# Cross-attention, gated grouped self-attention and a top-two mixture of experts

A Trainium2 kernel in raw Bass, and a series of changes to it. Each change is traced through the code, then its result is given.

`build_program` runs four phases in turn: `project_queries`, `cross_attention`, `gated_attention` and `experts`. Each phase enters its own buffers and semaphores on a stack and gives each engine that it uses its own program inside one `nc.Block()`. SP loads from HBM, TensorE transposes and multiplies into PSUM banks, ScalarE and VectorE read those banks, and GpSimd works on SBUF only, for example on the low parts of operands split into F32R pairs. The loops are `Fori` loops over groups of 512 tokens, over the batches and over pairs of experts. Counting semaphores order the engines against each other, and many of them receive a starting credit, `ONE` or `TWO`, which the thresholds of their waits include.

## The inputs

The reference program's inputs, by name, type and shape:

~~~text
x: float32 [32, 64, 256]
ctx_1024: float32 [32, 1601, 256]
fside_1x16xSxS2_0: float32 [1, 16, 64, 1601]
L0_xattn_wq: float32 [256, 16, 16]
L0_xattn_bq: float32 [16, 16]
L0_xattn_wk: float32 [256, 16, 16]
L0_xattn_bk: float32 [16, 16]
L0_xattn_wv: float32 [256, 16, 16]
L0_xattn_bv: float32 [16, 16]
L0_xattn_wo: float32 [16, 16, 256]
L0_xattn_bo: float32 [256]
L0_attn_Wq: float32 [256, 2048]
L0_attn_Wk: float32 [256, 256]
L0_attn_Wv: float32 [256, 256]
L0_attn_Wg: float32 [256, 96]
L0_attn_Wo: float32 [2048, 256]
L0_ffn_W_router: float32 [256, 8]
L0_ffn_b_router: float32 [8]
L0_ffn_W1: float32 [8, 256, 1024]
L0_ffn_b1: float32 [8, 1024]
L0_ffn_W2: float32 [8, 1024, 256]
L0_ffn_b2: float32 [8, 256]
~~~

## The kernel

This version passes the check below. Parts that the changes do not touch are left out, as marked.

~~~python
from contextlib import ExitStack
import numpy as np
import concourse.bass as bass
from concourse import mybir
F32 = mybir.dt.float32
F32R = mybir.dt.float32r
ALU = mybir.AluOpType
ACT = mybir.ActivationFunctionType
AX = mybir.AxisListType
P = 128
B, LQ, D = 32, 64, 256
S = 1601
TOK = B * LQ
NT = TOK // P
KC = D // P
H, HD = 16, 16
HG = P // HD
NPAIR = H // 2
QH, NQ = 4, H // 4
SP = S + 1
COLS = [(0, 402), (402, 400), (802, 400), (1202, 400)]
HALVES = [(0, 802), (802, S)]
NCOL = len(COLS)
ST = -(-S // P)
LAST = S - (ST - 1) * P
TB = -(-ST // 2)
PIECES = 2 * NCOL
NEAR = {0: [2, 3], 1: [4], 2: [5], 3: [6, 7]}
FAR = {5: [0], 6: [1]}
EXP_AT = {1: (0, 0), 2: (0, 1), 4: (1, 0), 5: (1, 1)}
K_SLOT = 3
C_SLOTS = [0, 2, 4, 6]
SECOND_AT = HALVES[1][0] // P // 2
SUMS_AT, FOLD_AT, CT_AT = 1, 4, 5
GT = 4
GTOK = GT * P
NG = TOK // GTOK
EPS = 1e-5
LOWEST = -3.0e38
NH, KV, DH = 32, 4, 64
GH = NH // KV
QC = NH * DH // P
CH = GH // 2
GB = GTOK // LQ
UNITS = GT * KV
AHEAD, RING = 3, 4
NP = QC + KV + GB // 2 + 1
NPR = [-(-NP // 2), NP // 2]
MASKED = -1.0e30
NE, FF = 8, 1024
FC = FF // P
UT = 2
UTOK = UT * P
EU = NT // UT
UPB = FC // 2
Y_STEPS, Y_READ = 2, 1
def rows_of(t):
    return P if t < ST - 1 else LAST
def stand(eng, passed):
    eng.sem_inc(passed, 1)
def layer_norm(dve, nc, x_of, step, stats, mv, std, xn, chain, std_ready, passed):
# ... lines 62 to 69 left out
    dve.wait_ge(chain, at + 2 * GT)
    nc.vector.tensor_scalar(std[:, :], mv[:, :, 1], EPS, None, ALU.add).then_inc(chain, 1)
    dve.wait_ge(std_ready, step + 1)
    nc.vector.reciprocal(std[:, :], std[:, :]).then_inc(chain, 1)
# ... lines 74 to 78 left out
LN_STEPS = 2 * GT + 2
def layer_norm_root(act, nc, step, std, chain, std_ready):
    act.wait_ge(chain, step * LN_STEPS + 2 * GT + 1)
    nc.scalar.activation(std[:, :], std[:, :], ACT.Sqrt).then_inc(std_ready, 1)
def project_queries(nc, dram, keep):
    with ExitStack() as ctx:
        sb = lambda name, shape: ctx.enter_context(nc.sbuf_tensor(name, shape, F32))
        sem = lambda name: ctx.enter_context(nc.semaphore(name))
        wq = sb("wq", [P, KC, D])
        bq = sb("bq", [P, KC])
        stats, mv, std = sb("q_stats", [P, GT, 6]), sb("q_mv", [P, GT, 2]), sb("q_std", [P, GT])
        xn = sb("q_xn", [P, GT, D])
        xnT = sb("q_xnT", [P, KC, GTOK])
        turned = [ctx.enter_context(nc.psum_tensor(f"q_turned{k}", [P, GTOK], F32)) for k in range(KC)]
        proj = [ctx.enter_context(nc.psum_tensor(f"q_proj{c}", [P, GTOK], F32)) for c in range(KC)]
        loaded, chain, std_ready, normed = sem("q_loaded"), sem("q_chain"), sem("q_std_ready"), sem("q_normed")
        xT_filled, xT_kept = sem("q_xT_filled"), sem("q_xT_kept")
        q_filled, q_kept = sem("q_filled"), sem("q_kept")
        passed = sem("q_passed")
        x_all = sb("q_x", [P, NT, D])
        QT, ident = keep["heads"], keep["ident"]
        block = ctx.enter_context(nc.Block())
        @block.sync
        def _(sp):
            sp.dma_start(x_all[:, :, :], dram["x"].rearrange("(t p) d -> p t d", p=P)).then_inc(loaded, 16)
            sp.dma_start(ident[:, :], dram["ident"]).then_inc(loaded, 16)
            sp.dma_start(wq[:, :, :], dram["wq"].rearrange("(k p) n -> p k n", p=P)).then_inc(loaded, 16)
            sp.dma_start(bq[:, :], dram["bq"]).then_inc(loaded, 16)
            sp.dma_start(keep["headmask"][:, :], dram["headmask"]).then_inc(loaded, 16)
        @block.vector
        def _(dve):
            dve.wait_ge(loaded, 80)
            with dve.Fori(0, NG) as g:
                dve.wait_ge(xT_filled, KC * g)
                layer_norm(dve, nc, lambda j: x_all[:, bass.ds(g * GT + j, 1), :].rearrange("p a d -> p (a d)"),
                           g, stats, mv, std, xn, chain, std_ready, passed).then_inc(normed, 1)
                for c in range(KC):
                    dve.wait_ge(q_filled, KC * g + c + 1)
                    nc.vector.tensor_scalar(QT[:, c, bass.ds(g * GTOK, GTOK)], proj[c][:, :], bq[:, c:c + 1],
                                            float(HD) ** -0.5, ALU.add, ALU.mult).then_inc(q_kept, 1)
        @block.scalar
        def _(act):
            with act.Fori(0, NG) as g:
                layer_norm_root(act, nc, g, std, chain, std_ready)
                for k in range(KC):
                    act.wait_ge(xT_filled, KC * g + k + 1)
                    act.wait_ge(q_filled, KC * g)
                    nc.scalar.copy(xnT[:, k, :], turned[k][:, :]).then_inc(xT_kept, 1)
        @block.tensor
        def _(pe):
            pe.wait_ge(loaded, 80)
            with pe.Fori(0, NG) as g:
                pe.wait_ge(normed, g + 1)
                for k in range(KC):
                    pe.wait_ge(xT_kept, KC * g)
                    for j in range(GT):
                        last = nc.tensor.transpose(turned[k][:, j * P:(j + 1) * P], xn[:, j, k * P:(k + 1) * P], ident[:, :])
                    last.then_inc(xT_filled, 1)
                pe.wait_ge(xT_kept, KC * (g + 1))
                for c in range(KC):
                    pe.wait_ge(q_kept, KC * g)
                    for k in range(KC):
                        last = nc.tensor.matmul(proj[c][:, :], wq[:, k, c * P:(c + 1) * P], xnT[:, k, :],
                                                start=(k == 0), stop=(k == KC - 1))
                    last.then_inc(q_filled, 1)
def cross_attention(nc, dram, keep):
    with ExitStack() as ctx:
        sb = lambda name, shape, dt=F32: ctx.enter_context(nc.sbuf_tensor(name, shape, dt))
        bank = lambda name: ctx.enter_context(nc.psum_tensor(name, [P, 512], F32))
        sem = lambda name: ctx.enter_context(nc.semaphore(name))
        pair = lambda name, shape: [sb(name + part, shape, F32R) for part in ("_high", "_low")]
        raw_w = sb("raw_w", [P, KC, D])
        wk, wv = pair("wk", [P, KC, D]), pair("wv", [P, KC, D])
# ... lines 152 to 156 left out
        KT = pair("KT", [P, KC, SP])
        V = sb("V", [P, ST, NQ, 2, QH * HD], F32R)
        raw_q = sb("raw_q", [P, QH, LQ])
        QB = [pair(f"QB{r}", [P, QH, LQ]) for r in range(2)]
        probs = [sb(f"probs{r}", [P, 2, S]) for r in range(2)]
        PT = [pair(f"PT{r}", [P, 2, QH * LQ]) for r in range(2)]
# ... lines 163 to 190 left out
        ONE, TWO = 1, 2
# ... lines 192 to 202 left out
        def after(b, a):
            return (b, a + 1) if a + 1 < NQ else (b + 1, 0)
# ... lines 205 to 209 left out
        def _(sp):
            sp.dma_start(raw_w[:, :, :], dram["wk"].rearrange("(k p) n -> p k n", p=P)).then_inc(wk_loaded, 16)
            def load_context(b):
                for k in range(KC):
                    for half in range(2):
                        i = 2 * k + half
                        sp.wait_ge(c_ready, 4 * b + i - 1 + TWO)
                        sp.dma_start(raw_c[half][:, :], dram["ctxT"][bass.ds(b, 1), k, :, half * (SP // 2):(half + 1) * (SP // 2)]
                                     .rearrange("a p s -> p (a s)")).then_inc(c_loaded[half], 16)
            sp.sem_inc(c_ready, TWO)
            load_context(0)
            sp.wait_ge(w_step, 2)
            sp.dma_start(raw_w[:, :, :], dram["wv"].rearrange("(k p) n -> p k n", p=P)).then_inc(wv_loaded, 16)
            sp.dma_start(bk[:, :], dram["bk"]).then_inc(loaded, 16)
            sp.dma_start(bv[:, :], dram["bv"]).then_inc(loaded, 16)
            sp.dma_start(fold[:, :, :], dram["fold"]).then_inc(loaded, 16)
            sp.dma_start(bias[:, :, :], dram["bias"].rearrange("r p s -> p r s")).then_inc(loaded, 16)
            with sp.Fori(1, B) as b:
                load_context(b)
        @block.gpsimd
        def _(pool):
            def context_low(b):
                for i in range(2 * KC):
                    k, half = i // 2, i % 2
                    cols = slice(half * (SP // 2), (half + 1) * (SP // 2))
                    pool.wait_ge(c_high, 2 * KC * b + i + 1)
                    nc.gpsimd.tensor_tensor(cT[1][:, k, cols], raw_c[half][:, :], cT[0][:, k, cols].bitcast(F32),
                                            ALU.subtract).then_inc(c_ready, 1)
            def spread_q(b, a, again=True):
                r, u = a % 2, unit(b, a)
                mask = headmask[:, :].rearrange("p (h q) -> p h q", h=HG)[:, r * QH:(r + 1) * QH, :]
                q = heads[:, a // 2:a // 2 + 1, bass.ds(b * LQ, LQ)].to_broadcast([P, QH, LQ])
                if again:
                    pool.wait_ge(s_filled, PIECES * (u - 1))
                    pool.wait_ge(qb_ready, u)
                    stand(pool, passed)
                elif a:
                    pool.wait_ge(qb_ready, u)
                nc.gpsimd.tensor_tensor(QB[r][0][:, :, :], q, mask, ALU.mult).then_inc(q_high, 1)
                nc.gpsimd.tensor_tensor(raw_q[:, :, :], q, mask, ALU.mult).then_inc(q_raw, 1)
                pool.wait_ge(q_high, u + 1)
                pool.wait_ge(q_raw, u + 1)
                nc.gpsimd.tensor_tensor(QB[r][1][:, :, :], raw_q[:, :, :], QB[r][0][:, :, :].bitcast(F32),
                                        ALU.subtract).then_inc(qb_ready, 1)
            context_low(0)
            spread_q(0, 0, again=False)
            spread_q(0, 1, again=False)
            with pool.Fori(0, B - 1) as b:
                spread_q(b, 2)
                context_low(b + 1)
                spread_q(b, 3)
                spread_q(b + 1, 0)
                spread_q(b + 1, 1)
            spread_q(B - 1, 2)
            spread_q(B - 1, 3)
        @block.tensor
        def _(pe):
# ... lines 267 to 370 left out
            for j in range(NCOL):
                project_k(0, 0, j)
            pe.wait_ge(loaded, 64)
            for m in range(PIECES):
                piece(0, 0, m)
# ... lines 376 to 394 left out
        def _(act):
            def context_high(b, i):
                k, half = i // 2, i % 2
                cols = slice(half * (SP // 2), (half + 1) * (SP // 2))
                act.wait_ge(v_filled, TB * b + ONE)
                act.wait_ge(c_loaded[half], 32 * b + 16 * k + 16)
                nc.scalar.copy(cT[0][:, k, cols], raw_c[half][:, :]).then_inc(c_high, 1)
            def keep_k(b, c, j):
                at, n = COLS[j]
                act.wait_ge(k_filled, k_before(b, c, j) + 1)
                nc.scalar.activation(KT[0][:, c, at:at + n], proj_bank[k_bank(c, j)][:, 0:n], ACT.Identity,
                                     bias=bk[:, c:c + 1]).then_inc(k_high, 1)
            def keep_v(b, f):
                act.wait_ge(v_filled, TB * b + f + 1 + ONE)
# ... lines 409 to 411 left out
            def exponentials(b, a, i, half):
                u, r = unit(b, a), a % 2
                at, to = HALVES[half]
                act.wait_ge(max_ready, 2 * u + i + 1)
                if i == 0 and half == 0:
                    act.wait_ge(sums_taken, u - 1 + TWO)
                nc.scalar.activation(probs[r][:, i, at:to], probs[r][:, i, at:to], ACT.Exp, bias=neg_max[r][:, i:i + 1],
                                     accum_out=total[r][:, i, half:half + 1]).then_inc(exp_done, 1)
# ... lines 420 to 426 left out
            def keep_product(b, a):
                u = unit(b, a)
                r, before = turn_of(b, a, TB - 1)
                act.wait_ge(t_used[r], before + 1 + ONE)
                act.wait_ge(folded, u - 1 + TWO)
                nc.scalar.copy(raw_out[a % 2][:, :, :], out_bank[a % 2][:, 0:D].rearrange("p (h q) -> p h q", h=QH))\
                    .then_inc(out_read, 1)
            def step(b, a, before=None, near=True, far=True, fill=True):
                for f in range(TB):
                    if f + 1 < TB:
                        keep_turned(b, a, f + 1)
                    elif near:
                        keep_turned(*after(b, a), 0)
                    if f == 0 and before is not None:
                        keep_product(*before)
                    if near and f in EXP_AT:
                        exponentials(*after(b, a), *EXP_AT[f])
                    if fill and a == 0 and f in C_SLOTS:
                        context_high(b + 1, C_SLOTS.index(f))
                    if fill and a == 1 and 0 <= f - K_SLOT < NCOL:
                        keep_k(b + 1, 0, f - K_SLOT)
                    if fill and a == NQ - 1:
                        keep_v(b + 1, f)
                        if f < NCOL:
                            keep_k(b + 1, 1, f)
            act.sem_inc(v_filled, ONE)
            act.sem_inc(sums_taken, TWO)
            act.sem_inc(folded, TWO)
            for r in range(2):
                act.sem_inc(t_used[r], ONE)
            for i in range(2 * KC):
                context_high(0, i)
            act.wait_ge(loaded, 64)
            for j in range(NCOL):
                keep_k(0, 0, j)
# ... lines 462 to 478 left out
        def _(dve):
            def keep_k(b, c, j):
                at, n = COLS[j]
                dve.wait_ge(k_high, k_before(b, c, j) + 1)
                nc.vector.scalar_tensor_tensor(KT[1][:, c, at:at + n], proj_bank[k_bank(c, j)][:, 0:n], bk[:, c:c + 1],
                                               KT[0][:, c, at:at + n].bitcast(F32), ALU.add, ALU.subtract).then_inc(k_kept, 1)
            def keep_v(b, f):
                dve.wait_ge(v_high, TB * b + f + 1)
# ... lines 487 to 490 left out
            def logits(b, a, m):
# ... lines 492 to 497 left out
                nc.vector.tensor_tensor_reduce(probs[r][:, i, at:at + n], score_bank[m % 2][:, 0:n],
                                               bias[:, 2 * a + i, at:at + n], 1.0, LOWEST,
                                               ALU.add, ALU.max, top[r][:, i, j:j + 1]).then_inc(s_read, 1)
                if j == NCOL - 1:
                    dve.wait_ge(s_read, PIECES * u + m + 1 + TWO)
# ... lines 503 to 510 left out
            def invert_sums(b, a):
                u, r = unit(b, a), a % 2
                dve.wait_ge(exp_done, 4 * u + 4)
                nc.vector.tensor_tensor(inverse[r][:, :], total[r][:, :, 0], total[r][:, :, 1], ALU.add).then_inc(sums_taken, 1)
                dve.wait_ge(sums_taken, u + 1 + TWO)
                nc.vector.reciprocal(inverse[r][:, :], inverse[r][:, :]).then_inc(sums_step, 1)
# ... lines 517 to 523 left out
            def keep_heads(b):
                dve.wait_ge(ct_turned, b + 1)
                nc.vector.tensor_tensor(heads[:, :, bass.ds(b * LQ, LQ)], out_bank[1][:, 384:512].rearrange("p (h q) -> p h q", h=2),
                                        bv[:, :].rearrange("p (h x) -> p h x", x=1).to_broadcast([P, 2, LQ]), ALU.add).then_inc(ct_ready, 1)
            def step(b, a, before=None, near=True, far=True, fill=True):
                for f in range(TB):
                    if f + 1 < TB:
# ... lines 531 to 549 left out
            for i, (w, arrived) in enumerate(((wk, wk_loaded), (wv, wv_loaded))):
# ... lines 551 to 553 left out
                nc.vector.tensor_tensor(w[1][:, :, :], raw_w[:, :, :], w[0][:, :, :].bitcast(F32), ALU.subtract).then_inc(w_step, 1)
            dve.wait_ge(loaded, 64)
            for j in range(NCOL):
                keep_k(0, 0, j)
# ... lines 558 to 576 left out
def gated_attention(nc, dram, keep):
    with ExitStack() as ctx:
        sb = lambda name, shape: ctx.enter_context(nc.sbuf_tensor(name, shape, F32))
        bank = lambda name: ctx.enter_context(nc.psum_tensor(name, [P, 512], F32))
        sem = lambda name: ctx.enter_context(nc.semaphore(name))
# ... lines 582 to 589 left out
        QT = sb("a_QT", [P, QC, GTOK])
        KB = sb("a_KB", [P, KV, GB, 2, LQ])
        VB = sb("a_VB", [P, GB, KV, 2, DH])
        gate = sb("gate", [P, GT, NH * 3])
        gate_near, gate_mean = sb("gate_near", [P, GT, NH]), sb("gate_mean", [P, GT, NH])
        A = [sb(f"A{r}", [P, GH, LQ]) for r in range(RING)]
        top = [sb(f"a_top{r}", [P, GH]) for r in range(RING)]
        total = [sb(f"a_total{r}", [P, GH]) for r in range(RING)]
        AT = [sb(f"AT{r}", [P, CH, 2, LQ]) for r in range(2)]
        OT = [sb(f"OT{r}", [P, QC, 2, LQ]) for r in range(2)]
        proj_bank = [bank(f"a_proj_bank{r}") for r in range(2)]
        score_bank = [bank(f"a_score_bank{r}") for r in range(2)]
        turn_bank = [bank(f"a_turn_bank{r}") for r in range(2)]
        out_bank = [bank(f"a_out_bank{r}") for r in range(2)]
        loaded, w_loaded, late_loaded = sem("a_loaded"), sem("a_w_loaded"), sem("a_late_loaded")
        zeroed = sem("a_zeroed")
        heads_ready, bo_added = sem("heads_ready"), sem("bo_added")
        h_filled, h_added = sem("h_filled"), sem("h_added")
        chain, std_ready, normed = sem("a_chain"), sem("a_std_ready"), sem("a_normed")
        xT_filled, xT_kept, twice_ready = sem("a_xT_filled"), sem("a_xT_kept"), sem("twice_ready")
        p_filled, p_kept = sem("p_filled"), [sem(f"p_kept{r}") for r in range(2)]
        gate_step, gate_ready = sem("gate_step"), sem("gate_ready")
        s_filled, s_read = sem("a_s_filled"), sem("a_s_read")
        top_ready, moved, exp_done = sem("a_top_ready"), sem("a_moved"), sem("a_exp_done")
        sum_step, scale_ready, scaled, A_ready = sem("a_sum_step"), sem("a_scale_ready"), sem("a_scaled"), sem("A_ready")
        t_filled, t_kept, o_filled, o_kept = sem("a_t_filled"), sem("a_t_kept"), sem("o_filled"), sem("o_kept")
        w_filled, w_added = sem("w_filled"), sem("w_added")
        passed, passed_pool = sem("a_passed"), sem("a_passed_pool")
        x_all, CT, ident = keep["x_all"], keep["heads"], keep["ident"]
        N_LOAD, N_W, N_LATE = 3 * 16, 4 * 16, 3 * 16
        GATE_FILL = NP - 1
        block = ctx.enter_context(nc.Block())
        ONE = 1
        def since(g, per, n, ring):
            return g * per + max(n + 1 - ring, 0) + ONE
        @block.sync
        def _(sp):
            chunked = lambda ap: ap.rearrange("(k p) n -> p k n", p=P)
            sp.dma_start(wo_x[:, :, :], chunked(dram["wo_x"])).then_inc(loaded, 16)
            sp.dma_start(bo_x[:, :], dram["bo_x"]).then_inc(loaded, 16)
            sp.dma_start(x_all[:, :, :], dram["x"].rearrange("(t p) d -> p t d", p=P)).then_inc(loaded, 16)
            sp.dma_start(wq[:, :, :], chunked(dram["a_wq"])).then_inc(w_loaded, 16)
            sp.dma_start(wk[:, :, :], chunked(dram["a_wk"])).then_inc(w_loaded, 16)
            sp.dma_start(wv[:, :, :], chunked(dram["a_wv"])).then_inc(w_loaded, 16)
            sp.dma_start(wg[:, :, :], chunked(dram["a_wg"])).then_inc(w_loaded, 16)
            sp.dma_start(causal[:, :], dram["causal"]).then_inc(late_loaded, 16)
            sp.dma_start(at_last[:, :], dram["at_last"]).then_inc(late_loaded, 16)
            sp.dma_start(wo[:, :, :], chunked(dram["a_wo"])).then_inc(late_loaded, 16)
        @block.tensor
        def _(pe):
# ... lines 640 to 642 left out
            pe.sem_inc(h_filled, ONE)
            pe.wait_ge(loaded, N_LOAD)
            pe.wait_ge(zeroed, 2)
            with pe.Fori(0, NG) as g:
# ... lines 647 to 655 left out
                for k in range(KC):
                    for j in range(GT):
                        last = nc.tensor.transpose(proj_bank[k][:, j * P:(j + 1) * P], xn[:, j, k * P:(k + 1) * P], ident[:, :])
                    last.then_inc(xT_filled, 1)
                pe.wait_ge(xT_kept, KC * (g + 1))
                pe.wait_ge(w_loaded, N_W)
                for i in range(NP):
                    pe.wait_ge(p_kept[i % 2], g * NPR[i % 2] + i // 2 + ONE)
# ... lines 664 to 686 left out
                    last.then_inc(p_filled, 1)
                pe.wait_ge(late_loaded, N_LATE)
                for r in range(2):
                    pe.wait_ge(p_kept[r], (g + 1) * NPR[r] + ONE)
# ... lines 691 to 800 left out
        def _(act):
            act.sem_inc(t_kept, ONE)
            act.sem_inc(o_kept, ONE)
            act.sem_inc(p_kept[0], ONE)
            act.sem_inc(p_kept[1], ONE)
            act.wait_ge(zeroed, 2)
            with act.Fori(0, NG) as g:
                layer_norm_root(act, nc, g, std, chain, std_ready)
                for k in range(KC):
                    act.wait_ge(xT_filled, KC * g + k + 1)
                    nc.scalar.copy(xnT[:, k, :], proj_bank[k][:, :]).then_inc(xT_kept, 1)
                for i in range(0, NP - 1, 2):
                    keep_projection(act, g, i, lambda o, s, f: nc.scalar.activation(o, s, ACT.Copy, scale=f))
                act.wait_ge(p_filled, g * NP + NP)
                act.wait_ge(A_ready, g * UNITS + ONE)
                nc.scalar.activation(gate[:, :, :], proj_bank[GATE_FILL % 2][:, 0:GT * NH * 3].rearrange("p (t n) -> p t n", t=GT),
                                     ACT.Exp, scale=-1.0).then_inc(p_kept[0], 1)
                for n in range(-AHEAD, UNITS + 2):
                    if 0 <= n < UNITS:
                        act.wait_ge(t_filled, g * UNITS + n + 1 + ONE)
                        act.wait_ge(o_filled, since(g, UNITS, n, 2))
                        nc.scalar.copy(AT[n % 2][:, :, :, :], turn_bank[n % 2][:, :].rearrange("p (c b t) -> p c b t", c=CH, b=2))\
                            .then_inc(t_kept, 1)
                    if 1 <= n <= UNITS:
                        m = n - 1
                        j, kv = m // KV, m % KV
                        act.wait_ge(o_filled, g * UNITS + m + 1 + ONE)
                        act.wait_ge(w_filled, since(g, GT, j, 2))
                        nc.scalar.copy(OT[j % 2][:, kv * CH:(kv + 1) * CH, :, :].rearrange("p c b t -> p b c t"),
                                       out_bank[m % 2][:, :].rearrange("p (b c t) -> p b c t", b=2, c=CH)).then_inc(o_kept, 1)
                    if n + AHEAD < UNITS:
                        m = n + AHEAD
                        act.wait_ge(moved, g * UNITS + m + 1)
                        nc.scalar.activation(A[m % RING][:, :, :], A[m % RING][:, :, :], ACT.Exp).then_inc(exp_done, 1)
        @block.gpsimd
        def _(pool):
            pool.sem_inc(A_ready, ONE)
            nc.gpsimd.memset(KB[:, :, :, :, :], 0.0).then_inc(zeroed, 1)
            nc.gpsimd.memset(VB[:, :, :, :, :], 0.0).then_inc(zeroed, 1)
            pool.wait_ge(loaded, N_LOAD)
            with pool.Fori(0, NG) as g:
                pool.wait_ge(h_filled, GT // 2 * g + ONE)
                nc.gpsimd.tensor_copy(heads[:, :, :], CT[:, :, bass.ds(g * GTOK, GTOK)]).then_inc(heads_ready, 1)
                tiles = x_all[:, bass.ds(g * GT, GT), :]
                nc.gpsimd.tensor_tensor(tiles, tiles, bo_x[:, :].rearrange("p (a n) -> p a n", a=1).to_broadcast([P, GT, D]),
                                        ALU.add).then_inc(bo_added, 1)
                pool.wait_ge(xT_kept, KC * (g + 1))
                stand(pool, passed_pool)
                for half in range(2):
                    last = nc.gpsimd.tensor_copy(xn_twice[:, :, half, :], xnT[:, :, :].rearrange("p k (b s) -> p (k b) s", s=LQ))
                last.then_inc(twice_ready, 1)
                pool.wait_ge(gate_ready, 2 * g + 2)
                for n in range(-AHEAD, UNITS):
                    if n + AHEAD < UNITS:
                        m = n + AHEAD
                        r = m % RING
                        pool.wait_ge(top_ready, g * UNITS + m + 1)
                        nc.gpsimd.tensor_tensor(A[r][:, :, :], A[r][:, :, :],
                                                top[r][:, :].rearrange("p (h a) -> p h a", a=1).to_broadcast([P, GH, LQ]),
                                                ALU.subtract).then_inc(moved, 1)
                    if 0 <= n + AHEAD - 1 < UNITS:
                        m = n + AHEAD - 1
                        r, j, kv = m % RING, m // KV, m % KV
                        pool.wait_ge(scale_ready, g * UNITS + m + 1)
                        nc.gpsimd.tensor_tensor(A[r][:, :, :], A[r][:, :, :],
                                                total[r][:, :].rearrange("p (h a) -> p h a", a=1).to_broadcast([P, GH, LQ]),
                                                ALU.mult).then_inc(scaled, 1)
                        pool.wait_ge(scaled, g * UNITS + m + 1)
                        nc.gpsimd.tensor_tensor(A[r][:, :, :], A[r][:, :, :],
                                                gate_mean[:, j, kv * GH:(kv + 1) * GH].rearrange("p (h a) -> p h a", a=1)
                                                .to_broadcast([P, GH, LQ]), ALU.add).then_inc(A_ready, 1)
def experts(nc, dram, keep, out):
    with ExitStack() as ctx:
        sb = lambda name, shape, dt=F32: ctx.enter_context(nc.sbuf_tensor(name, shape, dt))
        bank = lambda name: ctx.enter_context(nc.psum_tensor(name, [P, 512], F32))
        sem = lambda name: ctx.enter_context(nc.semaphore(name))
# ... lines 877 to 909 left out
        R_LESS = 2 * NT + 2
        ONE, TWO = 1, 2
        FREE = 2 * EU
        block = ctx.enter_context(nc.Block())
        @block.sync
        def _(sp):
            sp.dma_start(wr[:, :, :], dram["wr"].rearrange("(k p) n -> p k n", p=P)).then_inc(loaded, 16)
            sp.dma_start(br[:, :], dram["br"]).then_inc(loaded, 16)
            sp.dma_start(which[:, :], dram["which"]).then_inc(loaded, 16)
            def load_weights(e):
                sp.dma_start(raw_w1[:, :, :], dram["w1"][bass.ds(e, 1)].rearrange("a (k p) f -> p (a k) f", p=P)).then_inc(raw_loaded, 16)
                sp.dma_start(raw_w2[:, :, :], dram["w2"][bass.ds(e, 1)].rearrange("a (k p) f -> p (a k) f", p=P)).then_inc(raw_loaded, 16)
            def load_biases(e, r):
                sp.dma_start(b1[r][:, :], dram["b1"][bass.ds(e, 1)].rearrange("a p f -> p (a f)")).then_inc(b_loaded[r], 16)
                sp.dma_start(b2[r][:, :], dram["b2"][bass.ds(e, 1)].rearrange("a p f -> p (a f)")).then_inc(b_loaded[r], 16)
            load_weights(0)
            load_biases(0, 0)
            load_biases(1, 1)
            sp.wait_ge(w_low, 2)
            load_weights(1)
            with sp.Fori(1, NE // 2) as i:
                for r in range(2):
                    sp.wait_ge(w_low, 2 * (2 * i + r))
                    load_weights(2 * i + r)
                    sp.wait_ge(added, EU * (2 * i + r - 1))
                    load_biases(2 * i + r, r)
            sp.wait_ge(added, EU * NE)
            sp.dma_start(out.rearrange("(t p) d -> p t d", p=P), x_all[:, :, :]).then_inc(stored, 16)
            sp.wait_ge(stored, 16)
        @block.gpsimd
        def _(pool):
            def weights_low(e, r):
                for i, (raw, w) in enumerate(((raw_w1, w1[r]), (raw_w2, w2[r]))):
                    pool.wait_ge(w_high, 2 * e + i + 1)
                    nc.gpsimd.tensor_tensor(w[1][:, :, :], raw[:, :, :], w[0][:, :, :].bitcast(F32),
                                            ALU.subtract).then_inc(w_low, 1)
            pool.wait_ge(raw_loaded, 32)
            for raw, w in ((raw_w1, w1[0]), (raw_w2, w2[0])):
                nc.gpsimd.tensor_copy(w[0][:, :, :], raw[:, :, :]).then_inc(w_high, 1)
            weights_low(0, 0)
            weights_low(1, 1)
            with pool.Fori(1, NE // 2) as i:
                for r in range(2):
                    weights_low(2 * i + r, r)
        @block.tensor
        def _(pe):
            pe.sem_inc(down_filled, FREE)
            pe.sem_inc(xT_filled, ONE)
            pe.sem_inc(r_filled, ONE)
            pe.wait_ge(loaded, 48)
            with pe.Fori(0, NG) as g:
                pe.wait_ge(normed, g + 1)
                pe.wait_ge(xT_kept, 2 * KC * g + ONE)
                for k in range(KC):
                    for j in range(GT):
                        last = nc.tensor.transpose(up_bank[k][:, j * P:(j + 1) * P], xn[:, j, k * P:(k + 1) * P], ident[:, :])
                    last.then_inc(xT_filled, 1)
                pe.wait_ge(xT_kept, 2 * KC * (g + 1) + ONE)
                for j in range(GT):
                    for k in range(KC):
                        last = nc.tensor.matmul(down_bank[0][:, bass.ds((g * GT + j) * NE, NE)], xnT[:, k, j * P:(j + 1) * P],
                                                wr[:, k, :], start=(k == 0), stop=(k == KC - 1))
                last.then_inc(r_filled, 1)
            def three(to, left, right, n_k):
                todo = [(k, x, y) for k in range(n_k) for x, y in ((0, 0), (0, 1), (1, 0))]
                for i, (k, x, y) in enumerate(todo):
                    last = nc.tensor.matmul(to, left(k, x), right(k, y), start=(i == 0), stop=(i == len(todo) - 1))
                return last
            def up(e, r, g, s):
                u = e * EU + g
                for q in range(UPB):
                    pe.wait_ge(up_read, UPB * (u - 1) + q + 1 + UPB)
                    for half in range(2):
                        f = 2 * q + half
                        last = three(up_bank[q][:, half * UTOK:(half + 1) * UTOK], lambda k, x: w1[r][x][:, k, f * P:(f + 1) * P],
                                     lambda k, y: allT[y][:, k, bass.ds(g * UTOK, UTOK)], KC)
                    last.then_inc(up_filled, 1)
            def down(e, r, g, s):
                u = e * EU + g
                pe.wait_ge(h_kept, UPB * (u + 1) + TWO)
                pe.wait_ge(y_step, Y_STEPS * (u - 1) + Y_READ + FREE)
                for j in range(UT):
                    last = three(down_bank[s][:, j * D:(j + 1) * D], lambda f, x: hT[s][x][:, f, j * P:(j + 1) * P],
                                 lambda f, y: w2[r][y][:, f, :], FC)
                last.then_inc(down_filled, 1)
            pe.wait_ge(all_kept, NG + ONE)
            pe.wait_ge(r_step, 1)
            with pe.Fori(0, NE // 2) as i:
                for r in range(2):
                    pe.wait_ge(w_low, 2 * (2 * i + r + 1))
                    stand(pe, passed_pe)
                    with pe.Fori(0, EU // 2) as g:
                        for s in range(2):
                            up(2 * i + r, r, 2 * g + s, s)
                        for s in range(2):
                            down(2 * i + r, r, 2 * g + s, s)
        @block.scalar
        def _(act):
            act.sem_inc(xT_kept, ONE)
            act.sem_inc(up_read, UPB)
            with act.Fori(0, NG) as g:
                layer_norm_root(act, nc, g, std, chain, std_ready)
                act.wait_ge(all_kept, g + ONE)
                act.wait_ge(r_filled, g + ONE)
                for k in range(KC):
                    act.wait_ge(xT_filled, KC * g + k + 1 + ONE)
                    nc.scalar.copy(xnT[:, k, :], up_bank[k][:, :]).then_inc(xT_kept, 1)
                    nc.scalar.copy(allT[0][:, k, bass.ds(g * GTOK, GTOK)], up_bank[k][:, :]).then_inc(xT_kept, 1)
            act.wait_ge(r_step, R_LESS)
            nc.scalar.activation(logit[:, :, :], logit[:, :, :], ACT.Exp).then_inc(r_exp, 1)
            def weights_high(e, r):
                act.wait_ge(raw_loaded, 32 * (e + 1))
                act.wait_ge(down_filled, EU * (e - 1) + FREE)
                for raw, w in ((raw_w1, w1[r]), (raw_w2, w2[r])):
                    nc.scalar.copy(w[0][:, :, :], raw[:, :, :]).then_inc(w_high, 1)
            def relu(e, r, g, s):
                u = e * EU + g
# ... lines 1027 to 1049 left out
        def _(dve):
            dve.sem_inc(h_kept, TWO)
            dve.sem_inc(y_step, FREE)
            dve.sem_inc(all_kept, ONE)
            dve.wait_ge(loaded, 48)
            with dve.Fori(0, NG) as g:
                dve.wait_ge(xT_filled, KC * g + ONE)
                layer_norm(dve, nc, lambda j: x_all[:, bass.ds(g * GT + j, 1), :].rearrange("p a d -> p (a d)"),
                           g, stats, mv, std, xn, chain, std_ready, passed).then_inc(normed, 1)
                dve.wait_ge(xT_kept, 2 * KC * (g + 1) + ONE)
                stand(dve, passed)
                nc.vector.tensor_tensor(allT[1][:, :, bass.ds(g * GTOK, GTOK)], xnT[:, :, :],
                                        allT[0][:, :, bass.ds(g * GTOK, GTOK)].bitcast(F32), ALU.subtract).then_inc(all_kept, 1)
            dve.wait_ge(r_filled, NG + ONE)
            nc.vector.tensor_tensor(logit[:, :, :], down_bank[0][:, 0:NT * NE].rearrange("p (t e) -> p t e", t=NT),
                                    br[:, :].rearrange("p (a e) -> p a e", a=1).to_broadcast([P, NT, NE]), ALU.add).then_inc(r_step, 1)
            dve.wait_ge(r_step, 1)
            for t in range(NT):
                nc.vector.max(best[:, t, :], logit[:, t, :]).then_inc(r_step, 1)
            dve.wait_ge(r_step, 1 + NT)
            for t in range(NT):
                nc.vector.max_index(place[:, t, :], best[:, t, :], logit[:, t, :]).then_inc(r_step, 1)
            at = 1 + 2 * NT
            dve.wait_ge(r_step, at)
            nc.vector.tensor_tensor(logit[:, :, :], logit[:, :, :], best[:, :, 0:1].to_broadcast([P, NT, NE]), ALU.subtract).then_inc(r_step, 1)
            nc.vector.tensor_copy(placef[:, :, :], place[:, :, :]).then_inc(r_step, 1)
            dve.wait_ge(r_step, at + 2)
            ids = which[:, :].rearrange("p (a e) -> p a e", a=1).to_broadcast([P, NT, NE])
            nc.vector.tensor_tensor(first[:, :, :], ids, placef[:, :, 0:1].to_broadcast([P, NT, NE]), ALU.is_equal).then_inc(r_step, 1)
            nc.vector.tensor_tensor(second[:, :, :], ids, placef[:, :, 1:2].to_broadcast([P, NT, NE]), ALU.is_equal).then_inc(r_step, 1)
            dve.wait_ge(r_step, at + 4)
            nc.vector.tensor_tensor(first[:, :, :], first[:, :, :], second[:, :, :], ALU.add).then_inc(r_step, 1)
            dve.wait_ge(r_step, at + 5)
            dve.wait_ge(r_exp, 1)
            nc.vector.tensor_tensor(first[:, :, :], first[:, :, :], logit[:, :, :], ALU.mult).then_inc(r_step, 1)
            dve.wait_ge(r_step, at + 6)
            nc.vector.tensor_reduce(total[:, :], first[:, :, :], AX.X, ALU.add).then_inc(r_step, 1)
            dve.wait_ge(r_step, at + 7)
            nc.vector.reciprocal(total[:, :], total[:, :]).then_inc(r_step, 1)
            dve.wait_ge(r_step, at + 8)
            nc.vector.tensor_tensor(share[:, :].rearrange("p (e t) -> p e t", e=NE), first[:, :, :].rearrange("p t e -> p e t"),
                                    total[:, :].rearrange("p (a t) -> p a t", a=1).to_broadcast([P, NE, NT]),
                                    ALU.mult).then_inc(r_step, 1)
            dve.wait_ge(r_step, at + 9)
            def h_low(e, r, g, s):
# ... lines 1095 to 1099 left out
            def add_share(e, r, g, s):
# ... lines 1101 to 1103 left out
                nc.vector.tensor_tensor(y[s][:, :, :], down_bank[s][:, :].rearrange("p (t n) -> p t n", t=UT),
                                        b2[r][:, :].rearrange("p (t n) -> p t n", t=1).to_broadcast([P, UT, D]), ALU.add).then_inc(y_step, 1)
                dve.wait_ge(y_step, Y_STEPS * u + 1 + FREE)
                nc.vector.tensor_tensor(y[s][:, :, :], y[s][:, :, :],
                                        share[:, bass.ds(e * NT + g * UT, UT)].rearrange("p (t n) -> p t n", n=1)
                                        .to_broadcast([P, UT, D]), ALU.mult).then_inc(y_step, 1)
                dve.wait_ge(y_step, Y_STEPS * u + 2 + FREE)
                nc.vector.tensor_tensor(tiles, tiles, y[s][:, :, :], ALU.add).then_inc(added, 1)
            with dve.Fori(0, NE // 2) as i:
                for r in range(2):
                    dve.wait_ge(b_loaded[r], 32 * (i + 1))
                    stand(dve, passed)
                    with dve.Fori(0, EU // 2) as g:
                        for s in range(2):
                            h_low(2 * i + r, r, 2 * g + s, s)
                        for s in range(2):
                            add_share(2 * i + r, r, 2 * g + s, s)
def build_program(nc, dram, out):
    with ExitStack() as ctx:
        sb = lambda where, name, shape: where.enter_context(nc.sbuf_tensor(name, shape, F32))
        keep = {"ident": sb(ctx, "ident", [P, P])}
        with ExitStack() as middle:
            keep["heads"] = sb(middle, "heads_all", [P, KC, TOK])
            with ExitStack() as inner:
                keep["headmask"] = sb(inner, "headmask", [P, HG * LQ])
                project_queries(nc, dram, keep)
                cross_attention(nc, dram, keep)
            keep["x_all"] = sb(middle, "x_all", [P, NT, D])
            gated_attention(nc, dram, keep)
            experts(nc, dram, keep, out)
def laid_out(inputs):
    c = np.ascontiguousarray
    a = {k: np.asarray(v) for k, v in inputs.items()}
    repeated = lambda v: np.broadcast_to(v.reshape(1, -1), (P, v.size))
    rows = np.arange(P) // HD
    query = np.arange(P) % LQ
    f = np.float32
    r = {
        "x": a["x"].reshape(TOK, D),
        "ctxT": np.pad(a["ctx_1024"].transpose(0, 2, 1), ((0, 0), (0, 0), (0, 1))).reshape(B, KC, P, SP),
        "bias": a["fside_1x16xSxS2_0"].reshape(NPAIR, P, S),
        "wq": a["L0_xattn_wq"].reshape(D, D),
# ... lines 1146 to 1167 left out
        "causal": np.tile(np.where(query[:, None] >= np.arange(LQ)[None, :], f(0), f(MASKED)), (1, GH)),
        "at_last": np.where(query == LQ - 1, f(1 / LQ), f(0))[:, None],
        "which": np.tile(np.arange(NE, dtype=f), (P, 1)),
    }
    return {k: c(v) for k, v in r.items()}
def kernel(**inputs):
# ... lines 1174 to 1177 left out
    dram = {name: nc.dram_tensor("in_" + name, v.shape, mybir.dt.from_np(v.dtype), kind="ExternalInput").ap()
            for name, v in arrays.items()}
    out = nc.dram_tensor("out", (TOK, D), F32, kind="ExternalOutput").ap()
# ... lines 1181 to 1184 left out
~~~

## The check

Each version is built for the chip and then run in the instruction-level simulator with its race detector on. The run must end, and the outputs must be finite and agree with the reference within bounds. A version can fail by a data race (a PSUM bank conflict among them), a semaphore race, a deadlock, NaN or inf, wrong values, a read of memory that it has not written, or a refusal by the build. The simulator fills memory that was never written with NaN and refuses most reads of bytes that still belong to an earlier tile.

## Change 1, to the kernel above

~~~diff
--- before.py
+++ after.py
@@ -616,7 +616,7 @@
         w_filled, w_added = sem("w_filled"), sem("w_added")
         passed, passed_pool = sem("a_passed"), sem("a_passed_pool")
         x_all, CT, ident = keep["x_all"], keep["heads"], keep["ident"]
-        N_LOAD, N_W, N_LATE = 3 * 16, 4 * 16, 3 * 16
+        N_LOAD, N_W, N_LATE = 2 * 16, 4 * 16, 3 * 16
         GATE_FILL = NP - 1
         block = ctx.enter_context(nc.Block())
         ONE = 1
~~~

The change lowers `N_LOAD`, the count of `loaded` for which engines in `gated_attention` wait, from three transfers' worth to two. Two things are to be checked: whether the wait on `loaded` proves that `x_all` has landed before GpSimd adds `bo_x` into it, and whether the same wait proves that `wo_x` and `bo_x` have landed before their first readers.

SP starts three transfers with no wait between them, into `wo_x`, `bo_x` and `x_all`, and each carries `.then_inc(loaded, 16)`. GpSimd passes `pool.wait_ge(loaded, N_LOAD)` and then adds `bo_x` into `tiles`, a slice of `x_all`. With `N_LOAD` = 32, the increments of `wo_x` and `bo_x` alone meet that wait. `x_all`, 16 KiB in each partition, may have delivered nothing, and its late arrival would also overwrite the sums.

The three transfers lie over 128 partitions, so each uses 16 DMA engines. The Trainium skill's page "DMA: Bandwidth & Descriptors" states that every engine posts its own +1, and that a partial count does not tell which bytes have landed. Ten engines done with all three transfers post 30 and an eleventh posts 2. That is 32 while five engines still owe their shares of `wo_x` and `bo_x`.

So 32 stands for no particular transfers, and any of the three operands may be incomplete. GpSimd's wait on `loaded` is a semaphore race.

Verdict: it fails with a semaphore race.

Result: the version failed with a semaphore race.

~~~text
SemaphoreRace: Pool (I-5399) waits for semaphore $147 a_loaded >= 32, which can be met by SP (I-4005) (incremented it to 16), SP (I-4006) (incremented it to 32) and also by SP (I-4006) (incremented it to 32), SP (I-4007) (incremented it to 48): on hardware the wait may pass after either.
~~~

## Change 2, to the kernel above

~~~diff
--- before.py
+++ after.py
@@ -25,11 +25,11 @@
 LAST = S - (ST - 1) * P
 TB = -(-ST // 2)
 PIECES = 2 * NCOL
-NEAR = {0: [2, 3], 1: [4], 2: [5], 3: [6, 7]}
-FAR = {5: [0], 6: [1]}
-EXP_AT = {1: (0, 0), 2: (0, 1), 4: (1, 0), 5: (1, 1)}
-K_SLOT = 3
-C_SLOTS = [0, 2, 4, 6]
+NEAR = {0: [3], 1: [4], 2: [5], 3: [6], 4: [7]}
+FAR = {5: [0, 1], 6: [2]}
+EXP_AT = {1: (0, 0), 3: (0, 1), 5: (1, 0), 6: (1, 1)}
+K_SLOT = 2
+C_AT = {(0, 0): 0, (0, 2): 1, (0, 4): 2, (1, 0): 3}
 SECOND_AT = HALVES[1][0] // P // 2
 SUMS_AT, FOLD_AT, CT_AT = 1, 4, 5
 GT = 4
@@ -93,10 +93,11 @@
         proj = [ctx.enter_context(nc.psum_tensor(f"q_proj{c}", [P, GTOK], F32)) for c in range(KC)]
         loaded, chain, std_ready, normed = sem("q_loaded"), sem("q_chain"), sem("q_std_ready"), sem("q_normed")
         xT_filled, xT_kept = sem("q_xT_filled"), sem("q_xT_kept")
-        q_filled, q_kept = sem("q_filled"), sem("q_kept")
+        q_filled, q_kept, bq_ready = sem("q_filled"), sem("q_kept"), sem("bq_ready")
         passed = sem("q_passed")
         x_all = sb("q_x", [P, NT, D])
         QT, ident = keep["heads"], keep["ident"]
+        ONE = 1
         block = ctx.enter_context(nc.Block())
         @block.sync
         def _(sp):
@@ -121,11 +122,17 @@
             with act.Fori(0, NG) as g:
                 layer_norm_root(act, nc, g, std, chain, std_ready)
                 for k in range(KC):
-                    act.wait_ge(xT_filled, KC * g + k + 1)
-                    act.wait_ge(q_filled, KC * g)
+                    act.wait_ge(xT_filled, KC * g + k + 1 + ONE)
+                    act.wait_ge(q_filled, KC * g + ONE)
                     nc.scalar.copy(xnT[:, k, :], turned[k][:, :]).then_inc(xT_kept, 1)
+                for c in range(KC):
+                    act.wait_ge(q_filled, KC * g + c + 1 + ONE)
+                    nc.scalar.activation(QT[:, c, bass.ds(g * GTOK, GTOK)], proj[c][:, :], ACT.Identity,
+                                         bias=bq[:, c:c + 1], scale=float(HD) ** -0.5).then_inc(q_kept, 1)
         @block.tensor
         def _(pe):
+            pe.sem_inc(xT_filled, ONE)
+            pe.sem_inc(q_filled, ONE)
             pe.wait_ge(loaded, 80)
             with pe.Fori(0, NG) as g:
                 pe.wait_ge(normed, g + 1)
@@ -441,8 +448,8 @@
                         keep_product(*before)
                     if near and f in EXP_AT:
                         exponentials(*after(b, a), *EXP_AT[f])
-                    if fill and a == 0 and f in C_SLOTS:
-                        context_high(b + 1, C_SLOTS.index(f))
+                    if fill and (a, f) in C_AT:
+                        context_high(b + 1, C_AT[a, f])
                     if fill and a == 1 and 0 <= f - K_SLOT < NCOL:
                         keep_k(b + 1, 0, f - K_SLOT)
                     if fill and a == NQ - 1:
~~~

The change reschedules score pieces, exponentials and context copies in `cross_attention`, adds ScalarE writes of `QT` in `project_queries`, and gives `xT_filled` and `q_filled` a starting credit. Two things are to be checked: whether VectorE's waits on `q_filled` and `xT_filled` still prove that the fills they guard are complete, and whether the VectorE and ScalarE writes to each `QT` slice are ordered and agree.

TensorE now runs `pe.sem_inc(xT_filled, ONE)` and `pe.sem_inc(q_filled, ONE)` before its loop, and ScalarE's waits on these two add `ONE`. VectorE's lines are unchanged: at g = 0, c = 0, `dve.wait_ge(q_filled, KC * g + c + 1)` asks for 1, which the credit alone supplies. VectorE gets there right behind its first `layer_norm`, whose last instruction raises `normed`. Only after `normed` does TensorE transpose, wait for ScalarE's two copies and start the first matmul into `proj[0]`. VectorE's `tensor_scalar` therefore reads `proj[0]` while nothing has been written there. `dve.wait_ge(xT_filled, KC * g)` is short by one as well, but at g = 0 it guards nothing.

Both engines also write `QT[:, c, bass.ds(g * GTOK, GTOK)]`, each behind a wait on `q_filled`, and neither waits for the other's write of the slice. VectorE stores (proj + bq) × 0.25 and ScalarE proj × 0.25 + bq, with `bq` as loaded, so the slices are unordered and disagree. ScalarE's write needs `q_filled` at 2, a finished fill, so the read of unwritten PSUM comes first.

Verdict: it reads memory that it has not written, or goes out of bounds.

Result: the version read memory that it had not written, or went out of bounds.

~~~text
RuntimeError: Attempt to read data for psum tensor q_proj0 (id: 3) accessed memory that's uninitialized
~~~

## Change 3, to the kernel above

~~~diff
--- before.py
+++ after.py
@@ -943,8 +943,8 @@
                     pool.wait_ge(w_high, 2 * e + i + 1)
                     nc.gpsimd.tensor_tensor(w[1][:, :, :], raw[:, :, :], w[0][:, :, :].bitcast(F32),
                                             ALU.subtract).then_inc(w_low, 1)
-            pool.wait_ge(raw_loaded, 32)
-            for raw, w in ((raw_w1, w1[0]), (raw_w2, w2[0])):
+            for i, (raw, w) in enumerate(((raw_w1, w1[0]), (raw_w2, w2[0]))):
+                pool.wait_ge(raw_loaded, 16 * (i + 1))
                 nc.gpsimd.tensor_copy(w[0][:, :, :], raw[:, :, :]).then_inc(w_high, 1)
             weights_low(0, 0)
             weights_low(1, 1)
~~~

The change makes GpSimd wait for `raw_loaded` separately before each of its two first weight copies in `experts`, at 16 and then 32. Two things are to be checked: whether `raw_loaded` at 16 proves that all of `raw_w1` has landed, and whether each `w_high` increment still tells `weights_low` that the high part it subtracts is complete.

`load_weights(0)` starts two transfers on SP with no wait between them, into `raw_w1` and `raw_w2`, and both carry `.then_inc(raw_loaded, 16)`. Each covers 128 partitions. By the Trainium skill's page "DMA: Bandwidth & Descriptors" such a transfer runs on 16 engines that finish independently, each posting +1 for its own share. Eight engines that have finished both transfers post 16, while the other eight still owe their shares, half the partitions of `raw_w1`. At i = 0, `pool.wait_ge(raw_loaded, 16 * (i + 1))` passes on that count just as on the sixteen increments of `raw_w1`. The `tensor_copy` behind it may read bytes that have not arrived.

The second threshold, 32, is the full count of both transfers, since `load_weights(1)` stands behind `sp.wait_ge(w_low, 2)`. Each copy raises `w_high` once and `weights_low(0, 0)` waits for 1, then 2, so the counting there holds. It vouches only for a copy whose source the first wait never proved. That first wait on `raw_loaded` is a semaphore race.

Verdict: it fails with a semaphore race.

Result: the version failed with a semaphore race.

~~~text
SemaphoreRace: Pool (I-5661) waits for semaphore $184 raw_loaded >= 16, which can be met by SP (I-5589) (incremented it to 16) and also by SP (I-5590) (incremented it to 32): on hardware the wait may pass after either.
~~~

## Change 4, to the kernel above

This one passes the check and is taken as given; later changes start from it.

~~~diff
--- before.py
+++ after.py
@@ -25,11 +25,11 @@
 LAST = S - (ST - 1) * P
 TB = -(-ST // 2)
 PIECES = 2 * NCOL
-NEAR = {0: [2, 3], 1: [4], 2: [5], 3: [6, 7]}
-FAR = {5: [0], 6: [1]}
-EXP_AT = {1: (0, 0), 2: (0, 1), 4: (1, 0), 5: (1, 1)}
-K_SLOT = 3
-C_SLOTS = [0, 2, 4, 6]
+NEAR = {0: [3], 1: [4], 2: [5], 3: [6], 4: [7]}
+FAR = {5: [0, 1], 6: [2]}
+EXP_AT = {1: (0, 0), 3: (0, 1), 5: (1, 0), 6: (1, 1)}
+K_SLOT = 2
+C_AT = {(0, 0): 0, (0, 2): 1, (0, 4): 2, (1, 0): 3}
 SECOND_AT = HALVES[1][0] // P // 2
 SUMS_AT, FOLD_AT, CT_AT = 1, 4, 5
 GT = 4
@@ -93,10 +93,11 @@
         proj = [ctx.enter_context(nc.psum_tensor(f"q_proj{c}", [P, GTOK], F32)) for c in range(KC)]
         loaded, chain, std_ready, normed = sem("q_loaded"), sem("q_chain"), sem("q_std_ready"), sem("q_normed")
         xT_filled, xT_kept = sem("q_xT_filled"), sem("q_xT_kept")
-        q_filled, q_kept = sem("q_filled"), sem("q_kept")
+        q_filled, q_kept, bq_ready = sem("q_filled"), sem("q_kept"), sem("bq_ready")
         passed = sem("q_passed")
         x_all = sb("q_x", [P, NT, D])
         QT, ident = keep["heads"], keep["ident"]
+        ONE = 1
         block = ctx.enter_context(nc.Block())
         @block.sync
         def _(sp):
@@ -108,35 +109,41 @@
         @block.vector
         def _(dve):
             dve.wait_ge(loaded, 80)
+            nc.vector.tensor_scalar(bq[:, :], bq[:, :], float(HD) ** -0.5, None, ALU.mult).then_inc(bq_ready, 1)
             with dve.Fori(0, NG) as g:
-                dve.wait_ge(xT_filled, KC * g)
+                dve.wait_ge(xT_filled, KC * g + ONE)
                 layer_norm(dve, nc, lambda j: x_all[:, bass.ds(g * GT + j, 1), :].rearrange("p a d -> p (a d)"),
                            g, stats, mv, std, xn, chain, std_ready, passed).then_inc(normed, 1)
-                for c in range(KC):
-                    dve.wait_ge(q_filled, KC * g + c + 1)
-                    nc.vector.tensor_scalar(QT[:, c, bass.ds(g * GTOK, GTOK)], proj[c][:, :], bq[:, c:c + 1],
-                                            float(HD) ** -0.5, ALU.add, ALU.mult).then_inc(q_kept, 1)
         @block.scalar
         def _(act):
+            act.sem_inc(xT_kept, ONE)
+            act.sem_inc(q_kept, ONE)
+            act.wait_ge(bq_ready, 1)
             with act.Fori(0, NG) as g:
                 layer_norm_root(act, nc, g, std, chain, std_ready)
                 for k in range(KC):
-                    act.wait_ge(xT_filled, KC * g + k + 1)
-                    act.wait_ge(q_filled, KC * g)
+                    act.wait_ge(xT_filled, KC * g + k + 1 + ONE)
+                    act.wait_ge(q_filled, KC * g + ONE)
                     nc.scalar.copy(xnT[:, k, :], turned[k][:, :]).then_inc(xT_kept, 1)
+                for c in range(KC):
+                    act.wait_ge(q_filled, KC * g + c + 1 + ONE)
+                    nc.scalar.activation(QT[:, c, bass.ds(g * GTOK, GTOK)], proj[c][:, :], ACT.Identity,
+                                         bias=bq[:, c:c + 1], scale=float(HD) ** -0.5).then_inc(q_kept, 1)
         @block.tensor
         def _(pe):
+            pe.sem_inc(xT_filled, ONE)
+            pe.sem_inc(q_filled, ONE)
             pe.wait_ge(loaded, 80)
             with pe.Fori(0, NG) as g:
                 pe.wait_ge(normed, g + 1)
                 for k in range(KC):
-                    pe.wait_ge(xT_kept, KC * g)
+                    pe.wait_ge(xT_kept, KC * g + ONE)
                     for j in range(GT):
                         last = nc.tensor.transpose(turned[k][:, j * P:(j + 1) * P], xn[:, j, k * P:(k + 1) * P], ident[:, :])
                     last.then_inc(xT_filled, 1)
-                pe.wait_ge(xT_kept, KC * (g + 1))
+                pe.wait_ge(xT_kept, KC * (g + 1) + ONE)
                 for c in range(KC):
-                    pe.wait_ge(q_kept, KC * g)
+                    pe.wait_ge(q_kept, KC * g + ONE)
                     for k in range(KC):
                         last = nc.tensor.matmul(proj[c][:, :], wq[:, k, c * P:(c + 1) * P], xnT[:, k, :],
                                                 start=(k == 0), stop=(k == KC - 1))
@@ -441,8 +448,8 @@
                         keep_product(*before)
                     if near and f in EXP_AT:
                         exponentials(*after(b, a), *EXP_AT[f])
-                    if fill and a == 0 and f in C_SLOTS:
-                        context_high(b + 1, C_SLOTS.index(f))
+                    if fill and (a, f) in C_AT:
+                        context_high(b + 1, C_AT[a, f])
                     if fill and a == 1 and 0 <= f - K_SLOT < NCOL:
                         keep_k(b + 1, 0, f - K_SLOT)
                     if fill and a == NQ - 1:
~~~

## Change 5, on top of change 4

~~~diff
--- before.py
+++ after.py
@@ -137,7 +137,7 @@
             with pe.Fori(0, NG) as g:
                 pe.wait_ge(normed, g + 1)
                 for k in range(KC):
-                    pe.wait_ge(xT_kept, KC * g + ONE)
+                    pe.wait_ge(xT_kept, KC * g)
                     for j in range(GT):
                         last = nc.tensor.transpose(turned[k][:, j * P:(j + 1) * P], xn[:, j, k * P:(k + 1) * P], ident[:, :])
                     last.then_inc(xT_filled, 1)
~~~

The change removes `ONE` from the threshold of TensorE's `xT_kept` wait before the transposes in `project_queries`. Two things are to be checked: whether TensorE overwrites each `turned[k]` only after ScalarE has copied the previous group's contents into `xnT`, and whether the build and race detector accept a threshold of `KC * g`, zero in the first pass, on a semaphore that ScalarE credits with `ONE`.

TensorE's transposes write `turned[k]`, and ScalarE's `nc.scalar.copy(xnT[:, k, :], turned[k][:, :])` reads it and raises `xT_kept`. With the credit of 1 and two copies a group, `xT_kept` stands at 2g + 1 once group g - 1 is copied; the changed wait asks for 2g, one less. In the pass before, however, TensorE already went through `pe.wait_ge(xT_kept, KC * (g + 1) + ONE)` ahead of its matmuls. At g = 0 that wait asked for 3, while the changed one at g = 1 asks for 2. The Trainium skill's page "TensorE: Matmul & The Clock Gate" keeps matmuls in program order, so the next transposes start behind both copies.

At g = 0 the threshold 0 holds with or without the credit, and no earlier group's contents are in `turned`. Later, ScalarE alone raises the semaphore, in its queue's order. Its next copy, of `turned[0]`, needs `xT_filled` from transposes behind the k = 0 wait. The value is therefore exactly 2g + 1 at that wait, and 2g + 1 or 2g + 2 at the k = 1 wait. Either is above the threshold 2g, which the earlier wait has already proved, so no ambiguous increment can meet the wait.

Verdict: it passes the check.

Result: the version passed the check.
